# A change to a kernel

A Trainium2 kernel in raw Bass. Each change is traced through the code before it is run; then its result is given, and at the end why.

## The inputs

From the reference program:

~~~python
kernel_name = 'mk_seq_postln_d2_jaxref_r8_7caa44'
~~~

The reference program's inputs, by name, type and shape:

~~~text
L0_attn_x: float32 [4, 512, 128]
L0_attn_W_qkv: float32 [128, 384]
L0_attn_b_qkv: float32 [384]
L0_attn_W_out: float32 [128, 128]
L0_attn_b_out: float32 [128]
L0_ffn_w_gate: float32 [16, 128]
L0_ffn_w1_e: float32 [16, 64, 128]
L0_ffn_w3_e: float32 [16, 64, 128]
L0_ffn_w2_e: float32 [16, 128, 64]
L0_ffn_w1_s: float32 [128, 128]
L0_ffn_w3_s: float32 [128, 128]
L0_ffn_w2_s: float32 [128, 128]
L1_attn_Wq: float32 [128, 128]
L1_attn_bq: float32 [128]
L1_attn_Wk: float32 [128, 128]
L1_attn_bk: float32 [128]
L1_attn_Wv: float32 [128, 128]
L1_attn_bv: float32 [128]
L1_attn_Wo: float32 [128, 128]
L1_attn_bo: float32 [128]
L1_attn_random_matrix: float32 [8, 32]
L1_ffn_W: float32 [128, 128]
L1_ffn_b: float32 [128]
L1_ffn_R: float32 [8, 128]
L1_ffn_A: float32 [8, 16, 128]
L1_ffn_B: float32 [8, 128, 16]
~~~

## The kernel

This version passes the check below. Parts that the changes do not touch are left out, as marked.

~~~python
from contextlib import ExitStack
import numpy as np
import concourse.bass as bass
from concourse import mybir
P = 128
F32 = mybir.dt.float32
BF16 = mybir.dt.bfloat16
ALU = mybir.AluOpType
ACT = mybir.ActivationFunctionType
X = mybir.AxisListType.X
NB, T, D = 4, 512, 128
NT = T // P
H, DH = 16, 8
HG = 4
NG = H // HG
GROUPS = NB * NG
KROW = 125
SROW = 72
AHEAD = 2 * HG * NT + 4
START = HG * NT + 10
E0, F0, EP = 16, 64, 8
E1, R1 = 8, 16
M1 = 32
HW = HG * DH
KVW = 2 * DH + 1
OW = HW + HG
LN_EPS = 1e-5
CW = 3
EARLY_BASE = 2
MAX_LATER = 2
TAIL = [("root", 1, 3), ("chunk", 3, 0), ("flush", 3, 0), ("root", 3, 1), ("scale", 3, 1), ("O", 2, 0), ("scale", 1, 3),
# ... lines 32 to 38 left out
SLOTS = (("load", 1, "any", 0, 0), ("heads", -1, "any", 0, 1), ("heads", -1, "any", 1, 3), ("load", 1, "any", 1, 5),
# ... lines 40 to 47 left out
LAST_SLOTS = ((0, "gate", 0), (16, "combine", 0), (17, "gate", 1), (29, "combine", 1))
FIRST = ((0, "gate", 2, 0), (1, "heads", 3, 0), (2, "heads", 3, 1), (3, "heads", 3, 2), (4, "heads", 3, 3),
         (6, "attnT", 3, 0), (6, "proj", 3, 0), (8, "norm", 3, 0), (8, "combine", 2, 0), (11, "resT", 3, 0),
         (11, "gate", 3, 0), (21, "combine", 3, 0))
TAIL_BANK = {("O", 2): 4, ("x2T", 3): 4, ("AT", 2): 5, ("kp", 3): 4, ("Y1", 2): 6, ("qp", 3): 4, ("V", 3): 5, ("KV", 3): 1,
             ("KT", 3): 5, ("O", 3): 1, ("x3T", 2): 4, ("lg", 2): 4, ("la", 2): 0, ("AT", 3): 7, ("Y1", 3): 3, ("ghT", 2): 4,
             ("x3T", 3): 3, ("base", 2): 7, ("lg", 3): 5, ("la", 3): 0, ("base", 3): 6, ("ghT", 3): 4}
STEPS = ((0, "chunk", 0), (1, "norm1", 0), (4, "x2T", 0), (4, "kp", 0), (4, "V", 0), (4, "qp", 0), (5, "K", 0), (5, "K", 1),
         (6, "K", 2), (6, "K", 3), (7, "Q", 0), (7, "Q", 1), (7, "KV", 0), (8, "Q", 2), (8, "Q", 3), (8, "KT", 0),
         (9, "O", 0), (9, "O", 1), (10, "AT", 0), (11, "Y1", 0), (12, "norm2", 0), (13, "x3T", 0), (14, "la", 0),
         (14, "lg", 0), (16, "ghT", 0), (17, "Y2", 0), (18, "norm3", 0))
WARM = {("x2T", 3): 2, ("x3T", 3): 13, ("ghT", 3): 2, ("O", 3): 4, ("AT", 3): 3, ("KT", 3): 1}
EARLY = dict(w_kq=4 * D, b_rope=4, cos=T, sin=T, w_v=D, ident=P, bv_row=D)
LATE = dict(w_out=D, bout_row=D, wg=E0, reset16=NT * E0, reset8=NT * E1, w1=E0 * F0, w3=E0 * F0, w2=EP * D, w1s=D, w3s=D, w2s=D,
            wq1=D, wk1=D, wv1=D, wo1=D, rbd=H * M1, bq_col=1, bk_col=1, bv1_row=D, bo1_row=D, mask=HW,
            lr=E1, la=E1 * R1, lw=D, lb=D, lb_row=D)
def columns(widths):
    at, out = 0, {}
    for name, n in widths.items():
        out[name] = (at, at + n)
        at += n
    return out, at
EARLY_AT, EARLY_N = columns(EARLY)
LATE_AT, LATE_N = columns(LATE)
LATE_FIRST = LATE_AT["reset8"][1]
LATE_PIECES = 8
def program(nc, x_in, xT_in, early_in, late_in, identb_in, ones_in, stack_dram, w_dram, out):
    with ExitStack() as ctx:
        def sb(name, shape, dt=F32):
            return ctx.enter_context(nc.sbuf_tensor(name, shape, dt))
        def sem(name):
            return ctx.enter_context(nc.semaphore(name))
        early = sb("early", [P, EARLY_N])
        late = sb("late", [P, LATE_N])
        c_ = {k: early[:, a:b] for k, (a, b) in EARLY_AT.items()}
        c_.update({k: late[:, a:b] for k, (a, b) in LATE_AT.items()})
        ident = c_["ident"]
        identb = sb("identb", [P, P], BF16)
        xT = sb("xT", [P, NB * T])
        res = sb("res", [P, NB * NT, D])
        z = sb("z", [P, 3, NT, D])
        rot = sb("rot", [P, 4, T])
        parts = sb("parts", [P, 2, 3, T], BF16)
        QS = [sb(f"QS{i}", [P, H, T], BF16) for i in range(2)]
        KS = [sb(f"KS{i}", [P, H, T], BF16) for i in range(2)]
        VA = [sb(f"VA{i}", [P, NT, H, 32]) for i in range(2)]
        probs = sb("probs", [P, 2, HG, T])
        OU = sb("OU", [P, 2, NG, T])
# ... lines 96 to 107 left out
        plus1 = sb("plus1", [P, 1])
# ... lines 109 to 116 left out
        VK = sb("VK", [P, NT, 2 * NG, KVW])
        kvt = sb("kvt", [P, P])
        KVB = sb("KVB", [P, NG, OW])
# ... lines 120 to 128 left out
        QF = A1.rearrange("p (i c t) -> p i c t", i=2, c=NT)
        KF = B1[:, 0:4 * T].rearrange("p (n f) -> p n f", n=NT)
# ... lines 131 to 136 left out
        psum = ctx.enter_context(nc.psum_tensor("psum", [P, 8, 512], F32))
        ps = [psum[:, i, :] for i in range(8)]
        x_ld, rope_ld, table_ld, early_ld, late0_ld, late_ld, ones_ld, init_pool, init_dve, vsum_done = (
            sem(n) for n in ("x_ld", "rope_ld", "table_ld", "early_ld", "late0_ld", "late_ld", "ones_ld", "init_pool",
                             "init_dve", "vsum_done"))
        warm_set, pad_pool, pad_dve = (sem(n) for n in ("warm_set", "pad_pool", "pad_dve"))
        res_ld = [sem(f"res_ld{b}") for b in range(NB)]
        sm_full, sm_free, s_full, exp_done, pv_done, o_evac = (
            sem(n) for n in ("sm_full", "sm_free", "s_full", "exp_done", "pv_done", "o_evac"))
        ps_full = [sem(f"ps_full{i}") for i in range(8)]
        rot0_done, rot_done, v_done, maxq_done, maxp_done, identb_ld = (
            sem(n) for n in ("rot0_done", "rot_done", "v_done", "maxq_done", "maxp_done", "identb_ld"))
        split_done = [sem(f"split_done{i}") for i in range(2)]
        parts_st = [sem(f"parts_st{i}") for i in range(2)]
        qk_ld = [[sem(f"qk_ld{i}_{g}") for g in range(NG)] for i in range(2)]
        maxrow_ld = [sem(f"maxrow_ld{i}") for i in range(2)]
        attn_done, attnT_done, resT_done, x2T_done, x3T_done = (
            sem(n) for n in ("attn_done", "attnT_done", "resT_done", "x2T_done", "x3T_done"))
        sum_done = [sem(f"sum_done{k}") for k in range(4)]
        stat_done = [sem(f"stat_done{k}") for k in range(4)]
# ... lines 157 to 162 left out
        dve_chain, pool_chain = (sem(n) for n in ("dve_chain", "pool_chain"))
# ... lines 164 to 168 left out
        MISC = 7
        HALVES = GROUPS * NT * 2
        SCORES = GROUPS * NT * HG
        PAIRS = EP + 1
        last = NB - 1
        ropes = [("rope", 0, m) for m in range(4)] + [("rope", 1, m) for m in (0, 2)]
        RAMP = AHEAD - START
        def maxima_at(w):
            return 2 + (w % 2 == 0 and w // 2 < RAMP)
        def maxima_until(w):
            return START + 2 * (w + 1) + min(w // 2 + 1, RAMP)
        slots = [[] for _ in range(HALVES)]
        for G in range(1, GROUPS):
# ... lines 182 to 191 left out
        for at, kind, b in LAST_SLOTS:
            slots[32 * last + at].append((kind, b, 0))
        beside = [[] for _ in range(NB * PAIRS + 21)]
        for at, kind, b, i in FIRST:
# ... lines 196 to 252 left out
        def features_of(b):
            return 4 * b + (2 if b == last else 4)
        def two_banks(u):
            return psum[:, turn[u][0]:turn[u][0] + 2, :]
        def sm_bank(u):
            return ps[(4, 5, 0, 1, 2, 3)[u % 6] if u < HG * NT else 3 + u % 3]
        def bank_of(u):
            return ps[turn[u][0]]
        def wait_free(eng, u):
            bank, n = turn[u]
            if n:
                eng.wait_ge(*read_out(uses[bank][n - 1]))
        def wait_full(eng, u):
            bank, n = turn[u]
            eng.wait_ge(ps_full[bank], n + 1 - sum(v[0] == "y_e" for v in uses[bank][:n]))
        def fullness(u):
            return ps_full[turn[u][0]]
        block = ctx.enter_context(nc.Block())
        @block.sync
        def _(sp):
            sp.dma_start(xT[:, 0:T], xT_in[:, 0:T]).then_inc(rope_ld, 16)
            for a, z_, done in (("w_kq", "w_kq", rope_ld), ("b_rope", "sin", table_ld), ("w_v", "bv_row", early_ld)):
                cols = slice(EARLY_AT[a][0], EARLY_AT[z_][1])
                sp.dma_start(early[:, cols], early_in[:, cols]).then_inc(done, 16)
            sp.dma_start(xT[:, T:2 * T], xT_in[:, T:2 * T]).then_inc(x_ld, 16)
            def store_part(b, i, p):
                sp.wait_ge(split_done[i], 3 * b + p + 1)
                rows_ = stack_dram[b, i].rearrange("(x y d) h t -> x y d h t", x=3, y=3)
                rows_ = rows_[p] if i == 0 else rows_[:, p]
                sp.dma_start(rows_.rearrange("c d h t -> (d h) c t"),
                             parts[:, i, p, :].unsqueeze(1).to_broadcast([P, 3, T])).then_inc(parts_st[i], 16)
            def load_stack(b, g, i):
                sp.wait_ge(parts_st[i], 48 * (b + 1))
                if b < 2 and g == 0:
                    if i:
                        sp.wait_ge(*((pad_pool, 3) if b else (pad_dve, 1)))
                    else:
                        sp.wait_ge(pad_pool, b + 1)
                if b >= 2:
                    sp.wait_ge(s_full, NG * HG * NT * (b - 2) + HG * NT * (g + 1))
                h0, h1 = HG * g, HG * (g + 1)
                sp.dma_start((KS, QS)[i][b % 2][0:SROW, h0:h1, :], stack_dram[b, i, :, h0:h1, :])\
                    .then_inc(qk_ld[b % 2][g], 16)
            def load_max(G):
                sp.wait_ge(maxp_done, G + 1)
                g = G % NG
                dst = QS[(G // NG) % 2][KROW:KROW + 3, HG * g:HG * (g + 1), :]
                sp.dma_start(dst.rearrange("i h (q t) -> i (h q) t", q=NT), maxp[:, G % 2, :])\
                    .then_inc(maxrow_ld[G % 2], 16)
            def load_res(b):
                sp.dma_start(res[:, b * NT:(b + 1) * NT, :], x_in[b * T:(b + 1) * T, :].rearrange("(n p) d -> p n d", p=P))\
                    .then_inc(res_ld[b], 16)
            def load_late(j):
                if j == 0:
                    sp.dma_start(late[:, 0:LATE_FIRST], late_in[:, 0:LATE_FIRST]).then_inc(late0_ld, 16)
                    return
                n = LATE_N - LATE_FIRST
                c0, c1 = (LATE_FIRST + n * (j - 1 + k) // LATE_PIECES for k in range(2))
                sp.dma_start(late[:, c0:c1], late_in[:, c0:c1]).then_inc(late_ld, 16)
            def store_weights(b):
                sp.wait_ge(wT_done, b + 1)
                sp.dma_start(w_dram[b], wT[:, :].unsqueeze(1).to_broadcast([E0, 8, T])).then_inc(w_st, 16)
            def load_weights(j):
                b, p = divmod(j, EP)
                if p == 0:
                    sp.wait_ge(w_st, 16 * (b + 1))
                if j >= CW:
                    b0, p0 = divmod(j - CW, EP)
                    sp.wait_ge(hid_done, b0 * PAIRS + p0 + 1)
                src = w_dram[b, 2 * p:2 * p + 2].rearrange("e r t -> (e r) t").unsqueeze(1).to_broadcast([16, 8, T])
                sp.dma_start(cw[:, j % CW, :], src).then_inc(cw_ld[j % CW], 16)
            sp.dma_start(identb[:, :], identb_in).then_inc(identb_ld, 16)
            for i in range(2):
                sp.wait_ge(pad_pool, i + 1)
                sp.dma_start(KS[i][KROW:KROW + 3, :, :], ones_in).then_inc(ones_ld, 16)
            for p in range(3):
                for i in range(2):
                    store_part(0, i, p)
            for g in range(NG):
                for i in range(2):
                    load_stack(0, g, i)
            sp.dma_start(xT[:, 2 * T:], xT_in[:, 2 * T:]).then_inc(x_ld, 16)
            load_max(0)
            for i in range(2):
                for p in range(3):
# ... lines 338 to 359 left out
            for b in range(NB):
                sp.wait_ge(res_done[3], b + 1)
                sp.dma_start(out[b * T:(b + 1) * T, :].rearrange("(n p) d -> p n d", p=P),
                             outb[:, b * NT:(b + 1) * NT, :]).then_inc(stored, 16)
            sp.wait_ge(stored, 16 * NB)
        @block.gpsimd
        def _(pool):
            n = [0]
            def link(ins):
                n[0] += 1
                ins.then_inc(pool_chain, 1)
                pool.wait_ge(pool_chain, n[0])
            def tt(o, a, b, op):
                return nc.gpsimd.tensor_tensor(out=o, in0=a, in1=b, op=op)
            def rope_split(b, i):
                v = rot[:, 2 * i, :]
                pool.wait_ge(rot_done, 2 * (b - 1) + i + 1)
                pool.wait_ge(parts_st[i], 48 * b)
                link(tt(v, v, c_["cos"], ALU.mult))
                link(tt(rot[:, 2 * i + 1, :], rot[:, 2 * i + 1, :], c_["sin"], ALU.mult))
                link(tt(v, v, rot[:, 2 * i + 1, :], ALU.add))
                nc.gpsimd.tensor_scalar(parts[:, i, 0, :], v, 1.0, None, ALU.mult).then_inc(split_done[i], 1)
            def rest_split(b, i):
                v = rot[:, 2 * i, :]
                pool.wait_ge(split_done[i], 3 * b + 1)
                link(tt(v, v, parts[:, i, 0, :], ALU.subtract))
                nc.gpsimd.tensor_scalar(parts[:, i, 1, :], v, 1.0, None, ALU.mult).then_inc(split_done[i], 1)
                pool.wait_ge(split_done[i], 3 * b + 2)
                tt(parts[:, i, 2, :], v, parts[:, i, 1, :], ALU.subtract).then_inc(split_done[i], 1)
            def deviation(k, b):
                pool.wait_ge(stat_done[k], b + 1)
                link(nc.gpsimd.tensor_scalar(var[:, b, :], mv[:, b, :, 1], LN_EPS, None, ALU.add))
                tt(rstd[:, b, :], var[:, b, :], minus_half[:, :], ALU.pow).then_inc(rstd_done[k], 1)
            def add_row(name, k, b):
                v = res[:, b * NT:(b + 1) * NT, :]
                tt(v, v, c_[name].unsqueeze(1).to_broadcast([P, NT, D]), ALU.add).then_inc(bias_done[k], 1)
            def beside_pool(kind, a, m):
                if kind == "rope" and m % 2 == 0 and a:
                    rope_split(a, m // 2)
                if kind == "split":
                    rest_split(a, m)
                if kind == "dev" or kind == "norm" and a == last:
                    deviation(0, a)
                if kind == "root":
                    deviation(m, a)
                if kind == "norm1":
                    deviation(1, a)
                if kind == "norm2":
                    deviation(2, a)
                if kind == "norm3":
                    deviation(3, a)
                if kind == "x2T":
                    pool.wait_ge(x2T_done, a + 1)
                    add_row("bo1_row", 2, a)
                if kind == "x3T":
                    pool.wait_ge(x3T_done, a + 1)
                    add_row("lb_row", 3, a)
            link(nc.gpsimd.memset(minus_half[:, :], -0.5))
            nc.gpsimd.memset(warm_in[:, :], 0.0).then_inc(warm_set, 1)
            pool.wait_ge(warm_set, 1)
            for i, v in enumerate((B0, B1)):
                nc.gpsimd.memset(v[P // 2:P, :], 0.0).then_inc(pad_pool, 1)
                pool.wait_ge(pad_pool, i + 1)
            for i in range(2):
                link(nc.gpsimd.memset(VA[i][:, :, :, DH + 1:], 0.0))
                nc.gpsimd.memset(VA[i][:, :, :, DH:DH + 1], 1.0).then_inc(init_pool, 1)
                pool.wait_ge(init_pool, i + 1)
            nc.gpsimd.memset(VK[:, :, :, :], 1.0).then_inc(init_pool, 1)
            pool.wait_ge(init_pool, 3)
            link(nc.gpsimd.memset(ones_b[:, :], 1.0))
            link(nc.gpsimd.memset(minus1[:, :], -1.0))
            nc.gpsimd.memset(share_b[:, :], 1.0 / P).then_inc(init_pool, 1)
            pool.wait_ge(init_pool, 4)
            nc.gpsimd.memset(A1[P // 2:P, :], 0.0).then_inc(pad_pool, 1)
            pool.wait_ge(pad_pool, 3)
            pool.wait_ge(table_ld, 16)
            for i in range(2):
                beside_pool("rope", 1, 2 * i)
                beside_pool("split", 1, i)
            for w in range(HALVES):
                for s in slots[w]:
                    beside_pool(*s)
                if w % 32 == 27:
                    pool.wait_ge(late0_ld, 16)
                    pool.wait_ge(res_ld[w // 32], 16)
                    add_row("bout_row", 0, w // 32)
            for one in beside + [layer2]:
# ... lines 447 to 449 left out
        def _(pe):
            mm = nc.tensor.matmul
            tr = nc.tensor.transpose
            def scores_for_max(u):
                G, i = divmod(u, HG * NT)
                b, h, qt = G // NG, HG * (G % NG) + i // NT, i % NT
                if i == 0:
                    pe.wait_ge(qk_ld[b % 2][G % NG], 32 * (b // 2 + 1))
                if G == 0 and u >= 6:
                    pe.wait_ge(sm_free, u - 5)
                if G:
                    pe.wait_ge(sm_free, {16: 13, 17: 14, 18: 12}[u] if u < HG * NT + 3 else u - 2)
                mm(sm_bank(u)[:, :], QS[b % 2][0:KROW, h, qt * P:(qt + 1) * P], KS[b % 2][0:KROW, h, :],
                   start=True, stop=True).then_inc(sm_full, 1)
            def scores(v):
                n, j = divmod(v, HG)
# ... lines 466 to 475 left out
                mm(ps[v % 3][:, :], KS[b % 2][0:KROW + 3, h, kt * P:(kt + 1) * P], QS[b % 2][0:KROW + 3, h, :],
                   start=True, stop=True).then_inc(s_full, 1)
            def values(n):
                G, kt = divmod(n, NT)
# ... lines 480 to 486 left out
                for j in range(HG):
                    h = HG * (G % NG) + j
                    last_ = mm(ps[6][32 * j:32 * j + 32, :], VA[b % 2][:, kt, h, :], probs[:, n % 2, j, :],
                               start=(kt == 0), stop=(kt == NT - 1), tile_position=(0, 32 * j), skip_group_check=True)
                last_.then_inc(pv_done, 1)
            def base_layer(b):
                for t in range(NT):
                    n = b * T + t * P
                    mm(bank_of(("Y2", b, 0))[:, t * P:(t + 1) * P], xT[:, n:n + P], c_["lw"], start=(t == 0), stop=False,
                       skip_group_check=True)
            def plus_one(kind, b):
                pe.wait_ge(init_pool, 4)
                for i in range(4):
                    wait_free(pe, (kind, b, i))
                    mm(bank_of((kind, b, i))[:, :], ones_b[:, :], share_b[:, :], start=True, stop=False, skip_group_check=True)
            def beside_pe(kind, b, m):
# ... lines 503 to 519 left out
                def tile_of(t):
                    return xT[:, b * T + t * P:b * T + (t + 1) * P]
                def cols(t, n_=P):
                    return o[:, t * n_:(t + 1) * n_]
# ... lines 524 to 560 left out
                    pe.wait_ge(ghT_done, b + 1)
                if not (kind in ("K", "Q") and b == last or kind == "Y2" and b >= EARLY_BASE):
                    wait_free(pe, u)
                if kind == "rope":
                    if b and m == 0:
                        pe.wait_ge(x_ld, 16 * min(b, 2))
                    last_ = mm(o[:, :], c_["w_kq"][:, m * D:(m + 1) * D], xT[:, b * T:(b + 1) * T], start=True, stop=True)
                if kind == "val":
                    if b == 2:
                        pe.wait_ge(x_ld, 32)
                    for t in range(NT):
                        last_ = mm(cols(t), tile_of(t), c_["w_v"], start=True, stop=True)
                if kind == "max":
# ... lines 574 to 650 left out
                if kind == "Y2":
                    if b < EARLY_BASE:
                        base_layer(b)
                    for t in range(NT):
                        last_ = mm(cols(t), ghT[:, t * P:(t + 1) * P], c_["lb"], start=False, stop=True,
                                   skip_group_check=True)
                last_.then_inc(fullness(u), 1)
            def keep_warm(count, bank=ps[6]):
                for _ in range(count):
                    mm(bank[:, :], warm_in[:, 0:P], warm_in[:, :], start=True, stop=True)
            pe.wait_ge(warm_set, 1)
            keep_warm(11)
            pe.wait_ge(rope_ld, 32)
            for s in ropes[:4]:
                beside_pe(*s)
            pe.wait_ge(early_ld, 16)
            beside_pe("val", 0, 0)
            for s in ropes[4:]:
                beside_pe(*s)
            keep_warm(42)
            pe.wait_ge(rot_done, 2)
            for u in range(HG * NT + 1):
                scores_for_max(u)
                keep_warm(1)
            keep_warm(12)
            beside_pe("max", 0, 0)
# ... lines 677 to 682 left out
            def ahead():
                if u_next[0] < GROUPS * HG * NT:
                    scores_for_max(u_next[0])
                u_next[0] += 1
# ... lines 687 to 698 left out
            def down(i):
                b, p = divmod(i, PAIRS)
                pe.wait_ge(hid_done, i + 1)
                u = ("y_e", b, 0)
                if p == 0:
                    wait_free(pe, u)
                w2 = c_["w2s"] if p == EP else c_["w2"][:, p * D:(p + 1) * D]
                for t in range(NT):
                    last_ = mm(bank_of(u)[:, t * D:(t + 1) * D], hid[:, i % 3, t * P:(t + 1) * P], w2,
                               start=(p == 0 and t == 0), stop=(p == EP and t == NT - 1), skip_group_check=True)
                last_.then_inc(down_done, 1)
# ... lines 710 to 730 left out
        def _(act):
            fn = nc.scalar.activation
            def exps(v):
                n, j = divmod(v, HG)
                act.wait_ge(s_full, v + 1)
                if n >= 2:
                    act.wait_ge(pv_done, n - 1)
                fn(probs[:, n % 2, j, :], ps[v % 3][:, :], ACT.Exp, scale=float(DH) ** -0.5).then_inc(exp_done, 1)
            def outputs(G):
                b = G // NG
                act.wait_ge(pv_done, NT * (G + 1))
                if b >= 2 and G % NG == 0:
                    wait_full(act, ("heads", b - 2, 3))
                fn(OU[:, b % 2, G % NG, :], ps[6][:, :], ACT.Copy).then_inc(o_evac, 1)
            def beside_act(kind, a, m):
                u = (kind, a, m)
                if kind == "max":
                    wait_full(act, u)
                    if a >= 2:
                        act.wait_ge(maxrow_ld[a % 2], 16 * (a // 2))
                    fn(maxp[:, a % 2, :], bank_of(u)[0:3 * HG * NT, 0:P], ACT.Copy).then_inc(maxp_done, 1)
                if kind == "rope" and a:
                    wait_full(act, u)
                    act.wait_ge(split_done[m // 2], 3 * a)
                    fn(rot[:, m, :], bank_of(u)[:, :], ACT.Identity, bias=c_["b_rope"][:, m:m + 1])
                    lo, hi = slice(0, P // 2), slice(P // 2, P)
                    fn(rot[lo, m + 1, :], bank_of(u)[hi, :], ACT.Identity, bias=c_["b_rope"][hi, m:m + 1])
                    fn(rot[hi, m + 1, :], bank_of(u)[lo, :], ACT.Identity, bias=c_["b_rope"][lo, m:m + 1]).then_inc(rot_done, 1)
                if kind == "KV":
                    wait_full(act, u)
                    if a:
                        wait_full(act, ("KT", a - 1, 0))
                    fn(kvt[:, :], bank_of(u)[:, 0:P], ACT.Copy).then_inc(kvt_done, 1)
                if kind in ("attnT", "AT"):
                    wait_full(act, u)
# ... lines 766 to 769 left out
                    if kind == "attnT" and a:
                        wait_full(act, ("proj", a - 1, 0))
                    fn(attnT[:, :], bank_of(u)[:, :], ACT.Copy).then_inc(attnT_done, 1)
                if kind in ("resT", "x2T", "x3T"):
                    wait_full(act, u)
# ... lines 775 to 778 left out
                if kind == "gate":
                    wait_full(act, u)
                    if a:
                        act.wait_ge(wfin_done, a)
                    fn(rt[:, 0, :], bank_of(u)[:, 0:NT * E0], ACT.Exp, scale=-1.0).then_inc(expneg_done, 1)
                if kind == "combine":
                    wait_full(act, u)
                    if a:
                        act.wait_ge(w_st, 16 * a)
                    fn(wT[:, :], bank_of(u)[0:E0, :], ACT.Copy, scale=0.5).then_inc(wT_done, 1)
                if kind == "kp":
                    wait_full(act, u)
# ... lines 791 to 804 left out
                elif kind == "K":
# ... lines 806 to 809 left out
                    fn(ek_[:, i % 2, :], bank_of(u)[:, :], ACT.Exp)
                    fn(kone[:, i % 2, :], bank_of(u)[:, :], ACT.Identity, bias=plus1[:, 0:1]).then_inc(expk_done, 1)
                if kind == "Q" and a == last:
                    wait_full(act, u)
                    wait_full(act, (kind, a, m + 1))
                    if m == 0:
                        act.wait_ge(qf_done, 4 * a)
                    fn((eq_, qone)[m // 2], two_banks(u), ACT.Exp, bias=minus1[:, 0:1]).then_inc(expq_done, 1)
                elif kind == "Q":
                    i = 4 * a + m
# ... lines 820 to 822 left out
                    fn(eq_[:, i % 2, :], bank_of(u)[:, :], ACT.Exp)
                    fn(qone[:, i % 2, :], bank_of(u)[:, :], ACT.Identity, bias=plus1[:, 0:1]).then_inc(expq_done, 1)
                if kind == "lg":
                    act.wait_ge(lsub_done, a + 1)
                    fn(rl[:, 1, :], rl[:, 0, :], ACT.Exp).then_inc(lexp_done, 1)
                if kind == "la":
                    wait_full(act, u)
                    if a:
                        wait_full(act, ("ghT", a - 1, 0))
                    fn(gh.rearrange("p n d -> p (n d)"), bank_of(u)[:, :], ACT.Copy).then_inc(lh_done, 1)
                if kind == "ghT":
                    wait_full(act, u)
                    if a:
                        wait_full(act, ("Y2", a - 1, 0))
                    fn(ghT[:, :], bank_of(u)[:, :], ACT.Copy).then_inc(ghT_done, 1)
            act.wait_ge(init_dve, 1)
            fn(rt[:, 23, 0:1], plus1[:, 0:1], ACT.Exp)
            for p in range(2):
                for i in range(2):
                    act.wait_ge(vsum_done, 2 * p + i + 1)
                    fn(parts[:, i, p, :], rot[:, 2 * i, :], ACT.Copy).then_inc(split_done[i], 1)
            for s in ropes[4:]:
                beside_act(*s)
            beside_act("max", 0, 0)
            for v in range(4):
                exps(v)
            for n in range(HALVES // 2):
                for j in range(HG):
# ... lines 851 to 857 left out
            for i in range(NB * PAIRS):
                u = ("gate_e", i, 0)
                wait_full(act, u)
                if i >= 2:
                    act.wait_ge(hid_done, i - 1)
                fn(gate_s[:, i % 2, :], bank_of(u)[:, :], ACT.Tanh, scale=0.5).then_inc(tanh_done, 1)
                for s in beside[i]:
                    beside_act(*s)
# ... lines 866 to 868 left out
        def _(dve):
            V = nc.vector
            n = [0]
            def link(ins):
                n[0] += 1
                ins.then_inc(dve_chain, 1)
                dve.wait_ge(dve_chain, n[0])
            def after(ins):
                n[0] += 1
                at = n[0]
                ins.then_inc(dve_chain, 1)
                yield
                dve.wait_ge(dve_chain, at)
            urgent, routing = [], []
            def step(count):
                for _ in range(count):
                    while urgent or routing:
                        chain = urgent or routing
                        if next(chain[0], "end") != "end":
                            break
                        chain.pop(0)
            def finish(everything=False):
                while urgent or everything and routing:
                    step(1)
            def tt(o, a, b, op):
                return V.tensor_tensor(out=o, in0=a, in1=b, op=op)
            def r3(k, e, tile=rt):
                return tile[:, k, 0:NT * e].rearrange("p (t e) -> p t e", e=e)
            def z_of(k, b):
                return z[:, 2 if k == 1 else b % 2, :, :]
            def add_residual(k, b, y):
                dve.wait_ge(*((res_done[0] if k == 1 else bias_done[k]), b + 1))
                if k == 0 and b >= 2:
                    dve.wait_ge(res_done[0], b - 1)
                if k == 1 and b:
                    dve.wait_ge(res_done[1], b)
                if k == 2:
                    dve.wait_ge(*((res_done[3], b - 1) if b >= 2 else (res_done[0], b + 3)))
                if k == 3:
                    dve.wait_ge(res_done[2], b + 1)
                tt(z_of(k, b), y.rearrange("p (t d) -> p t d", d=D), res[:, b * NT:(b + 1) * NT, :], ALU.add)\
                    .then_inc(sum_done[k], 1)
# ... lines 911 to 925 left out
            def normalise(k, b):
                dve.wait_ge(rstd_done[k], b + 1)
                target = outb if k == 3 else res
                for t in range(NT):
                    ins = V.tensor_scalar(target[:, b * NT + t, :], z_of(k, b)[:, t, :], mv[:, b, t, 0:1],
                                          rstd[:, b, t:t + 1], ALU.subtract, ALU.mult)
                    if t == NT - 1:
                        ins.then_inc(res_done[k], 1)
                    yield
            def chosen(tile, vals, k, e, at, floor):
                rest, sel = r3(at + 1, e, tile), r3(at, e, tile)
                for t in range(NT):
                    ins = V.max(top8[:, t, 8 - k:16 - k], vals[:, t, :])
                yield from after(ins)
                for t in range(NT):
                    ins = V.match_replace(out=rest[:, t, :], in_to_replace=top8[:, t, 0:8], in_values=vals[:, t, :],
                                          imm_value=floor)
                yield from after(ins)
                yield from after(tt(sel, vals, rest, ALU.is_gt))
# ... lines 945 to 979 left out
            def lora_gates(b):
# ... lines 981 to 998 left out
                v = gh.rearrange("p n (e r) -> p n e r", r=R1)
                tt(v, v, gate8[:, :, :].unsqueeze(3).to_broadcast([P, NT, E1, R1]), ALU.mult).then_inc(gh_done, 1)
                yield
            def reduce_scores(u):
                G, i = divmod(u, HG * NT)
                dve.wait_ge(sm_full, u + 1)
                if i == 0 and G >= 4:
                    dve.wait_ge(maxq_done, G - 3)
                V.tensor_reduce(out=negmax[:, G % 4, i:i + 1], in_=sm_bank(u)[:, :], axis=X, op=ALU.max,
                                negate=True).then_inc(sm_free, 1)
            def split_max(G):
                dve.wait_ge(sm_free, HG * NT * (G + 1))
                if G >= 2:
                    wait_full(dve, ("max", G - 2, 0))
                v, r, o = negmax[:, G % 4, :], maxrem[:, G % 2, :], maxq[:, G % 2, :, :]
                yield from after(V.tensor_copy(o[:, 0, :], v))
                yield from after(tt(r, v, o[:, 0, :], ALU.subtract))
                yield from after(V.tensor_copy(o[:, 1, :], r))
                tt(o[:, 2, :], r, o[:, 1, :], ALU.subtract).then_inc(maxq_done, 1)
                yield
            def beside_dve(kind, a, m):
                u = (kind, a, m)
                if kind == "maxq":
                    urgent.insert(0, split_max(a))
# ... lines 1023 to 1029 left out
                if kind == "heads":
# ... lines 1031 to 1035 left out
                    tt(attn[:, a % 2, m, :].rearrange("p (h d) -> p h d", d=DH), v[:, :, 0:DH],
                       rden[:, m, :].unsqueeze(2).to_broadcast([P, H, DH]), ALU.mult).then_inc(attn_done, 1)
                if kind in ("proj", "Y1", "Y2"):
                    wait_full(dve, u)
# ... lines 1040 to 1094 left out
                if kind == "KT":
# ... lines 1096 to 1101 left out
                    tt(KVB[:, :, 0:HW].rearrange("p c (r k) -> p c r k", r=2),
                       kv[:, :, 0:2 * DH].unsqueeze(2).to_broadcast([P, NG, 2, 2 * DH]),
                       c_["mask"].rearrange("p (r k) -> p r k", r=2).unsqueeze(1).to_broadcast([P, NG, 2, 2 * DH]),
                       ALU.mult).then_inc(kvb_done, 1)
                    step(8)
                if kind == "O":
# ... lines 1108 to 1114 left out
                    tt(attn[:, a % 2, 2 * m:2 * m + 2, :].rearrange("p t (c h d) -> p (t c) h d", h=HG, d=DH),
                       v[:, :, 0:HW].rearrange("p g (h d) -> p g h d", d=DH),
                       inv.unsqueeze(3).to_broadcast([P, 2 * NG, HG, DH]), ALU.mult).then_inc(attn_done, 1)
                    step(4)
                if kind == "lg":
# ... lines 1120 to 1122 left out
                    link(V.tensor_reduce(out=mx, in_=lg, axis=X, op=ALU.max))
                    tt(r3(0, E1, rl), lg, mx.unsqueeze(2).to_broadcast([P, NT, E1]), ALU.subtract).then_inc(lsub_done, 1)
                    routing.append(lora_gates(a))
            V.memset(plus1[:, :], 1.0).then_inc(init_dve, 1)
            V.memset(A0[P // 2:P, :], 0.0).then_inc(pad_dve, 1)
            dve.wait_ge(pad_dve, 1)
            dve.wait_ge(table_ld, 16)
            for i in range(2):
                for m in (2 * i, 2 * i + 1):
                    wait_full(dve, ("rope", 0, m))
                    V.scalar_tensor_tensor(out=rot[:, m, :], in0=ps[m][:, :], scalar=c_["b_rope"][:, m:m + 1],
                                           in1=c_["cos"] if m % 2 == 0 else c_["sin"],
                                           op0=ALU.add, op1=ALU.mult).then_inc(rot0_done, 1)
                dve.wait_ge(rot0_done, 2 * i + 2)
                tt(rot[:, 2 * i, :], rot[:, 2 * i, :], rot[:, 2 * i + 1, :], ALU.add).then_inc(vsum_done, 1)
            for i in range(2):
                dve.wait_ge(split_done[i], 1)
                tt(rot[:, 2 * i, :], rot[:, 2 * i, :], parts[:, i, 0, :], ALU.subtract).then_inc(vsum_done, 1)
            for i in range(2):
                dve.wait_ge(split_done[i], 2)
                tt(parts[:, i, 2, :], rot[:, 2 * i, :], parts[:, i, 1, :], ALU.subtract).then_inc(split_done[i], 1)
            dve.wait_ge(early_ld, 16)
            beside_dve("val", 0, 0)
            for u in range(START):
# ... lines 1147 to 1161 left out
            for i in range(NB * PAIRS):
# ... lines 1163 to 1173 left out
                if p == EP:
                    V.scalar_tensor_tensor(out=hid[:, i % 3, :], in0=h_, scalar=0.5, in1=bank_of(u)[:, :],
                                           op0=ALU.mult, op1=ALU.mult).then_inc(hid_done, 1)
                else:
                    tt(prod[:, i % 2, :], h_, bank_of(u)[:, :], ALU.mult).then_inc(prod_done, 1)
                    step(2)
                    dve.wait_ge(prod_done, b * EP + p + 1)
                    j = b * EP + p
                    dve.wait_ge(cw_ld[j % CW], 16 * (j // CW + 1))
                    tt(hid[:, i % 3, :], prod[:, i % 2, :], cw[:, j % CW, :], ALU.mult).then_inc(hid_done, 1)
                step(3)
                for s in beside[i]:
# ... lines 1186 to 1189 left out
def rows(v):
    return np.broadcast_to(np.asarray(v)[None, :], (P, v.shape[0]))
def kernel(**inputs):
    import concourse.bacc as bacc
    from concourse.bass_utils import run_bass_kernel_spmd as run
    import ml_dtypes
    a = {k: np.asarray(v) for k, v in inputs.items()}
    x = a["L0_attn_x"].reshape(NB * T, D)
    f = np.arange(D)
    order = f % H * DH + f // H
    partner = f % H * DH + (f // H + DH // 2) % DH
    d = f // H
    w, bq = a["L0_attn_W_qkv"], a["L0_attn_b_qkv"]
    wq, wk, wv = w[:, :D], w[:, D:2 * D], w[:, 2 * D:]
    b_q, b_k = bq[:D], bq[D:2 * D]
    inv = (1.0 / np.float32(10000.0) ** (np.arange(0, DH, 2, dtype=np.float32) / np.float32(DH))).astype(np.float32)
    ang = (np.arange(T, dtype=np.float32)[None, :] * inv[d % (DH // 2)][:, None]).astype(np.float64)
    sign = np.where(d < DH // 2, -1.0, 1.0)[:, None]
    early = dict(w_kq=np.concatenate([wk[:, order], wk[:, partner], wq[:, order], wq[:, partner]], 1), w_v=wv,
                 b_rope=np.stack([b_k[order], b_k[partner], b_q[order], b_q[partner]], 1),
                 cos=np.cos(ang).astype(np.float32), sin=(np.sin(ang) * sign).astype(np.float32),
                 ident=np.eye(P, dtype=np.float32), bv_row=rows(bq[2 * D:]))
    r = a["L1_attn_random_matrix"]
    rbd = np.zeros((D, H * M1), np.float32)
    for h in range(H):
        rbd[h * DH:(h + 1) * DH, h * M1:(h + 1) * M1] = r
    mask = np.zeros((P, HW), np.float32)
    for h in range(HG):
        mask[h * M1:(h + 1) * M1, h * DH:(h + 1) * DH] = 1.0
    def reset(e):
        v = np.ones((P, NT, e), np.float32)
        v[:, :, 0] = 0.0
        return v.reshape(P, NT * e)
    w2 = a["L0_ffn_w2_e"].transpose(0, 2, 1).reshape(EP, 2 * F0, D).transpose(1, 0, 2).reshape(P, EP * D)
    late = dict(w_out=a["L0_attn_W_out"], bout_row=rows(a["L0_attn_b_out"]), wg=a["L0_ffn_w_gate"].T,
                w1=a["L0_ffn_w1_e"].reshape(E0 * F0, D).T, w3=a["L0_ffn_w3_e"].reshape(E0 * F0, D).T, w2=w2,
                w1s=a["L0_ffn_w1_s"].T, w3s=a["L0_ffn_w3_s"].T, w2s=a["L0_ffn_w2_s"].T, reset16=reset(E0),
                wq1=a["L1_attn_Wq"], wk1=a["L1_attn_Wk"], wv1=a["L1_attn_Wv"], wo1=a["L1_attn_Wo"], rbd=rbd,
                bq_col=a["L1_attn_bq"][:, None], bk_col=a["L1_attn_bk"][:, None],
                bv1_row=rows(a["L1_attn_bv"]), bo1_row=rows(a["L1_attn_bo"]), mask=mask,
                lr=a["L1_ffn_R"].T, la=a["L1_ffn_A"].reshape(E1 * R1, D).T, lw=a["L1_ffn_W"].T,
                lb=a["L1_ffn_B"].transpose(0, 2, 1).reshape(E1 * R1, D), lb_row=rows(a["L1_ffn_b"]), reset8=reset(E1))
    bf = ml_dtypes.bfloat16
    arrays = {
        "in_x": np.ascontiguousarray(x), "in_xT": np.ascontiguousarray(x.T),
        "in_early": np.ascontiguousarray(np.concatenate([early[k] for k in EARLY], 1)),
        "in_late": np.ascontiguousarray(np.concatenate([late[k] for k in LATE], 1)),
        "in_identb": np.eye(P).astype(bf),
        "in_ones": np.ones((3, H, T), bf),
    }
    nc = bacc.Bacc("TRN2", target_bir_lowering=False, num_devices=1)
    args = [nc.dram_tensor(k, v.shape, mybir.dt.from_np(v.dtype), kind="ExternalInput").ap() for k, v in arrays.items()]
    stack_dram = nc.dram_tensor("stack_dram", (NB, 2, 9 * DH, H, T), BF16, kind="Internal").ap()
    w_dram = nc.dram_tensor("w_dram", (NB, E0, 8, T), F32, kind="Internal").ap()
    out = nc.dram_tensor("out_y", (NB * T, D), F32, kind="ExternalOutput").ap()
# ... lines 1245 to 1248 left out
~~~

## The check

Each version is built for the chip and then run in the instruction-level simulator with its race detector on. The run must end, and the outputs must be finite and agree with the reference within bounds. A version can fail by a data race, a semaphore race, a deadlock, NaN or inf, wrong values, a read of memory that it has not written, or a refusal by the build. The simulator fills memory that was never written with NaN and refuses most reads of bytes that still belong to an earlier tile.

## Change 1, to the kernel above

~~~diff
--- before.py
+++ after.py
@@ -57,7 +57,8 @@
          (9, "O", 0), (9, "O", 1), (10, "AT", 0), (11, "Y1", 0), (12, "norm2", 0), (13, "x3T", 0), (14, "la", 0),
          (14, "lg", 0), (16, "ghT", 0), (17, "Y2", 0), (18, "norm3", 0))
 WARM = {("x2T", 3): 2, ("x3T", 3): 13, ("ghT", 3): 2, ("O", 3): 4, ("AT", 3): 3, ("KT", 3): 1}
-EARLY = dict(w_kq=4 * D, b_rope=4, cos=T, sin=T, w_v=D, ident=P, bv_row=D)
+BEGIN = dict(w_kq0=4 * D, b_rope0=4, cos0=T, sin0=T)
+EARLY = dict(w_v=D, ident=P, bv_row=D, w_kq=2 * D, b_rope=2, cos=T, sin=T)
 LATE = dict(w_out=D, bout_row=D, wg=E0, reset16=NT * E0, reset8=NT * E1, w1=E0 * F0, w3=E0 * F0, w2=EP * D, w1s=D, w3s=D, w2s=D,
             wq1=D, wk1=D, wv1=D, wo1=D, rbd=H * M1, bq_col=1, bk_col=1, bv1_row=D, bo1_row=D, mask=HW,
             lr=E1, la=E1 * R1, lw=D, lb=D, lb_row=D)
@@ -67,11 +68,12 @@
         out[name] = (at, at + n)
         at += n
     return out, at
+BEGIN_AT, BEGIN_N = columns(BEGIN)
 EARLY_AT, EARLY_N = columns(EARLY)
 LATE_AT, LATE_N = columns(LATE)
 LATE_FIRST = LATE_AT["reset8"][1]
 LATE_PIECES = 8
-def program(nc, x_in, xT_in, early_in, late_in, identb_in, ones_in, stack_dram, w_dram, out):
+def program(nc, x_in, xT_in, begin_in, early_in, late_in, identb_in, ones_in, stack_dram, w_dram, out):
     with ExitStack() as ctx:
         def sb(name, shape, dt=F32):
             return ctx.enter_context(nc.sbuf_tensor(name, shape, dt))
@@ -81,6 +83,8 @@
         late = sb("late", [P, LATE_N])
         c_ = {k: early[:, a:b] for k, (a, b) in EARLY_AT.items()}
         c_.update({k: late[:, a:b] for k, (a, b) in LATE_AT.items()})
+        begin = late[:, LATE_N - BEGIN_N:LATE_N]
+        c_.update({k: begin[:, a:b] for k, (a, b) in BEGIN_AT.items()})
         ident = c_["ident"]
         identb = sb("identb", [P, P], BF16)
         xT = sb("xT", [P, NB * T])
@@ -147,6 +151,7 @@
         rot0_done, rot_done, v_done, maxq_done, maxp_done, identb_ld = (
             sem(n) for n in ("rot0_done", "rot_done", "v_done", "maxq_done", "maxp_done", "identb_ld"))
         split_done = [sem(f"split_done{i}") for i in range(2)]
+        first_ld, rest_ld = sem("first_ld"), sem("rest_ld")
         parts_st = [sem(f"parts_st{i}") for i in range(2)]
         qk_ld = [[sem(f"qk_ld{i}_{g}") for g in range(NG)] for i in range(2)]
         maxrow_ld = [sem(f"maxrow_ld{i}") for i in range(2)]
@@ -271,10 +276,13 @@
         @block.sync
         def _(sp):
             sp.dma_start(xT[:, 0:T], xT_in[:, 0:T]).then_inc(rope_ld, 16)
-            for a, z_, done in (("w_kq", "w_kq", rope_ld), ("b_rope", "sin", table_ld), ("w_v", "bv_row", early_ld)):
-                cols = slice(EARLY_AT[a][0], EARLY_AT[z_][1])
-                sp.dma_start(early[:, cols], early_in[:, cols]).then_inc(done, 16)
+            n = 4 * D
+            sp.dma_start(begin[:, 0:n], begin_in[:, 0:n]).then_inc(rope_ld, 16)
+            sp.dma_start(begin[:, n:], begin_in[:, n:]).then_inc(table_ld, 16)
+            n = EARLY_AT["bv_row"][1]
+            sp.dma_start(early[:, 0:n], early_in[:, 0:n]).then_inc(early_ld, 16)
             sp.dma_start(xT[:, T:2 * T], xT_in[:, T:2 * T]).then_inc(x_ld, 16)
+            sp.dma_start(early[:, n:], early_in[:, n:]).then_inc(rest_ld, 16)
             def store_part(b, i, p):
                 sp.wait_ge(split_done[i], 3 * b + p + 1)
                 rows_ = stack_dram[b, i].rearrange("(x y d) h t -> x y d h t", x=3, y=3)
@@ -283,7 +291,7 @@
                              parts[:, i, p, :].unsqueeze(1).to_broadcast([P, 3, T])).then_inc(parts_st[i], 16)
             def load_stack(b, g, i):
                 sp.wait_ge(parts_st[i], 48 * (b + 1))
-                if b < 2 and g == 0:
+                if b == 0 and g == 1 or b == 1 and g == 0:
                     if i:
                         sp.wait_ge(*((pad_pool, 3) if b else (pad_dve, 1)))
                     else:
@@ -291,8 +299,18 @@
                 if b >= 2:
                     sp.wait_ge(s_full, NG * HG * NT * (b - 2) + HG * NT * (g + 1))
                 h0, h1 = HG * g, HG * (g + 1)
-                sp.dma_start((KS, QS)[i][b % 2][0:SROW, h0:h1, :], stack_dram[b, i, :, h0:h1, :])\
-                    .then_inc(qk_ld[b % 2][g], 16)
+                if b:
+                    src = stack_dram[b, i, :, h0:h1, :]
+                else:
+                    src = stack_dram[b, i].rearrange("(r d) h t -> r (d h) t", d=DH)[:, HW * g:HW * (g + 1), :]
+                    src = src.rearrange("r (d k) t -> r d (k t)", k=HG)
+                sp.dma_start((KS, QS)[i][b % 2][0:SROW, h0:h1, :], src).then_inc(qk_ld[b % 2][g], 16)
+            def first_heads(p):
+                sp.wait_ge(split_done[0], p + 1)
+                sp.wait_ge(pad_pool, 1)
+                for y in range(3):
+                    at = 3 * DH * p + DH * y
+                    sp.dma_start(KS[0][at:at + DH, 0:HG, :], parts[0:HW, 0, p, :]).then_inc(first_ld, 16)
             def load_max(G):
                 sp.wait_ge(maxp_done, G + 1)
                 g = G % NG
@@ -306,6 +324,8 @@
                 if j == 0:
                     sp.dma_start(late[:, 0:LATE_FIRST], late_in[:, 0:LATE_FIRST]).then_inc(late0_ld, 16)
                     return
+                if j == 1:
+                    sp.wait_ge(rot0_done, 4)
                 n = LATE_N - LATE_FIRST
                 c0, c1 = (LATE_FIRST + n * (j - 1 + k) // LATE_PIECES for k in range(2))
                 sp.dma_start(late[:, c0:c1], late_in[:, c0:c1]).then_inc(late_ld, 16)
@@ -326,9 +346,10 @@
                 sp.wait_ge(pad_pool, i + 1)
                 sp.dma_start(KS[i][KROW:KROW + 3, :, :], ones_in).then_inc(ones_ld, 16)
             for p in range(3):
+                first_heads(p)
                 for i in range(2):
                     store_part(0, i, p)
-            for g in range(NG):
+            for g in range(1, NG):
                 for i in range(2):
                     load_stack(0, g, i)
             sp.dma_start(xT[:, 2 * T:], xT_in[:, 2 * T:]).then_inc(x_ld, 16)
@@ -432,7 +453,7 @@
             pool.wait_ge(init_pool, 4)
             nc.gpsimd.memset(A1[P // 2:P, :], 0.0).then_inc(pad_pool, 1)
             pool.wait_ge(pad_pool, 3)
-            pool.wait_ge(table_ld, 16)
+            pool.wait_ge(rest_ld, 16)
             for i in range(2):
                 beside_pool("rope", 1, 2 * i)
                 beside_pool("split", 1, i)
@@ -454,7 +475,10 @@
                 G, i = divmod(u, HG * NT)
                 b, h, qt = G // NG, HG * (G % NG) + i // NT, i % NT
                 if i == 0:
-                    pe.wait_ge(qk_ld[b % 2][G % NG], 32 * (b // 2 + 1))
+                    if G:
+                        pe.wait_ge(qk_ld[b % 2][G % NG], 32 * (b // 2 + (G % (2 * NG) > 0)))
+                    else:
+                        pe.wait_ge(first_ld, 16 * 18)
                 if G == 0 and u >= 6:
                     pe.wait_ge(sm_free, u - 5)
                 if G:
@@ -564,7 +588,9 @@
                 if kind == "rope":
                     if b and m == 0:
                         pe.wait_ge(x_ld, 16 * min(b, 2))
-                    last_ = mm(o[:, :], c_["w_kq"][:, m * D:(m + 1) * D], xT[:, b * T:(b + 1) * T], start=True, stop=True)
+                        pe.wait_ge(rest_ld, 16)
+                    w_ = c_["w_kq"][:, m // 2 * D:(m // 2 + 1) * D] if b else c_["w_kq0"][:, m * D:(m + 1) * D]
+                    last_ = mm(o[:, :], w_, xT[:, b * T:(b + 1) * T], start=True, stop=True)
                 if kind == "val":
                     if b == 2:
                         pe.wait_ge(x_ld, 32)
@@ -667,7 +693,7 @@
             beside_pe("val", 0, 0)
             for s in ropes[4:]:
                 beside_pe(*s)
-            keep_warm(42)
+            keep_warm(28)
             pe.wait_ge(rot_done, 2)
             for u in range(HG * NT + 1):
                 scores_for_max(u)
@@ -751,11 +777,12 @@
                     fn(maxp[:, a % 2, :], bank_of(u)[0:3 * HG * NT, 0:P], ACT.Copy).then_inc(maxp_done, 1)
                 if kind == "rope" and a:
                     wait_full(act, u)
+                    act.wait_ge(rest_ld, 16)
                     act.wait_ge(split_done[m // 2], 3 * a)
-                    fn(rot[:, m, :], bank_of(u)[:, :], ACT.Identity, bias=c_["b_rope"][:, m:m + 1])
+                    fn(rot[:, m, :], bank_of(u)[:, :], ACT.Identity, bias=c_["b_rope"][:, m // 2:m // 2 + 1])
                     lo, hi = slice(0, P // 2), slice(P // 2, P)
-                    fn(rot[lo, m + 1, :], bank_of(u)[hi, :], ACT.Identity, bias=c_["b_rope"][hi, m:m + 1])
-                    fn(rot[hi, m + 1, :], bank_of(u)[lo, :], ACT.Identity, bias=c_["b_rope"][lo, m:m + 1]).then_inc(rot_done, 1)
+                    fn(rot[lo, m + 1, :], bank_of(u)[hi, :], ACT.Identity, bias=c_["b_rope"][hi, m // 2:m // 2 + 1])
+                    fn(rot[hi, m + 1, :], bank_of(u)[lo, :], ACT.Identity, bias=c_["b_rope"][lo, m // 2:m // 2 + 1]).then_inc(rot_done, 1)
                 if kind == "KV":
                     wait_full(act, u)
                     if a:
@@ -837,10 +864,18 @@
                     fn(ghT[:, :], bank_of(u)[:, :], ACT.Copy).then_inc(ghT_done, 1)
             act.wait_ge(init_dve, 1)
             fn(rt[:, 23, 0:1], plus1[:, 0:1], ACT.Exp)
+            def first_heads(p):
+                act.wait_ge(split_done[1], p + 1)
+                for x in range(3):
+                    at = 3 * DH * x + DH * p
+                    act.dma_start(QS[0][at:at + DH, 0:HG, :], parts[0:HW, 1, p, :]).then_inc(first_ld, 16)
+            act.wait_ge(pad_dve, 1)
             for p in range(2):
                 for i in range(2):
                     act.wait_ge(vsum_done, 2 * p + i + 1)
                     fn(parts[:, i, p, :], rot[:, 2 * i, :], ACT.Copy).then_inc(split_done[i], 1)
+                first_heads(p)
+            first_heads(2)
             for s in ropes[4:]:
                 beside_act(*s)
             beside_act("max", 0, 0)
@@ -1011,9 +1046,9 @@
                 if G >= 2:
                     wait_full(dve, ("max", G - 2, 0))
                 v, r, o = negmax[:, G % 4, :], maxrem[:, G % 2, :], maxq[:, G % 2, :, :]
-                yield from after(V.tensor_copy(o[:, 0, :], v))
+                yield from after(tt(o[:, 0, :], v, plus1[:, 0:1].to_broadcast([P, HG * NT]), ALU.mult))
                 yield from after(tt(r, v, o[:, 0, :], ALU.subtract))
-                yield from after(V.tensor_copy(o[:, 1, :], r))
+                yield from after(tt(o[:, 1, :], r, plus1[:, 0:1].to_broadcast([P, HG * NT]), ALU.mult))
                 tt(o[:, 2, :], r, o[:, 1, :], ALU.subtract).then_inc(maxq_done, 1)
                 yield
             def beside_dve(kind, a, m):
@@ -1130,8 +1165,8 @@
             for i in range(2):
                 for m in (2 * i, 2 * i + 1):
                     wait_full(dve, ("rope", 0, m))
-                    V.scalar_tensor_tensor(out=rot[:, m, :], in0=ps[m][:, :], scalar=c_["b_rope"][:, m:m + 1],
-                                           in1=c_["cos"] if m % 2 == 0 else c_["sin"],
+                    V.scalar_tensor_tensor(out=rot[:, m, :], in0=ps[m][:, :], scalar=c_["b_rope0"][:, m:m + 1],
+                                           in1=c_["cos0" if m % 2 == 0 else "sin0"],
                                            op0=ALU.add, op1=ALU.mult).then_inc(rot0_done, 1)
                 dve.wait_ge(rot0_done, 2 * i + 2)
                 tt(rot[:, 2 * i, :], rot[:, 2 * i, :], rot[:, 2 * i + 1, :], ALU.add).then_inc(vsum_done, 1)
@@ -1197,7 +1232,6 @@
     x = a["L0_attn_x"].reshape(NB * T, D)
     f = np.arange(D)
     order = f % H * DH + f // H
-    partner = f % H * DH + (f // H + DH // 2) % DH
     d = f // H
     w, bq = a["L0_attn_W_qkv"], a["L0_attn_b_qkv"]
     wq, wk, wv = w[:, :D], w[:, D:2 * D], w[:, 2 * D:]
@@ -1205,9 +1239,15 @@
     inv = (1.0 / np.float32(10000.0) ** (np.arange(0, DH, 2, dtype=np.float32) / np.float32(DH))).astype(np.float32)
     ang = (np.arange(T, dtype=np.float32)[None, :] * inv[d % (DH // 2)][:, None]).astype(np.float64)
     sign = np.where(d < DH // 2, -1.0, 1.0)[:, None]
-    early = dict(w_kq=np.concatenate([wk[:, order], wk[:, partner], wq[:, order], wq[:, partner]], 1), w_v=wv,
-                 b_rope=np.stack([b_k[order], b_k[partner], b_q[order], b_q[partner]], 1),
-                 cos=np.cos(ang).astype(np.float32), sin=(np.sin(ang) * sign).astype(np.float32),
+    cos, sin = np.cos(ang).astype(np.float32), (np.sin(ang) * sign).astype(np.float32)
+    d0 = f % HW // HG
+    head0 = f // HW * HG + f % HG
+    order0, partner0 = head0 * DH + d0, head0 * DH + (d0 + DH // 2) % DH
+    begin = dict(w_kq0=np.concatenate([wk[:, order0], wk[:, partner0], wq[:, order0], wq[:, partner0]], 1),
+                 b_rope0=np.stack([b_k[order0], b_k[partner0], b_q[order0], b_q[partner0]], 1),
+                 cos0=cos[d0 * H], sin0=sin[d0 * H])
+    early = dict(w_kq=np.concatenate([wk[:, order], wq[:, order]], 1), w_v=wv, b_rope=np.stack([b_k[order], b_q[order]], 1),
+                 cos=cos, sin=sin,
                  ident=np.eye(P, dtype=np.float32), bv_row=rows(bq[2 * D:]))
     r = a["L1_attn_random_matrix"]
     rbd = np.zeros((D, H * M1), np.float32)
@@ -1232,6 +1272,7 @@
     bf = ml_dtypes.bfloat16
     arrays = {
         "in_x": np.ascontiguousarray(x), "in_xT": np.ascontiguousarray(x.T),
+        "in_begin": np.ascontiguousarray(np.concatenate([begin[k] for k in BEGIN], 1)),
         "in_early": np.ascontiguousarray(np.concatenate([early[k] for k in EARLY], 1)),
         "in_late": np.ascontiguousarray(np.concatenate([late[k] for k in LATE], 1)),
         "in_identb": np.eye(P).astype(bf),
~~~

### Trace

1. Hunks in diff order.
   - Constants: `BEGIN` (w_kq0, b_rope0, cos0, sin0) is added; `EARLY` is reordered, with w_kq cut to 2*D and b_rope to 2.
   - `begin` becomes a view of the last BEGIN_N columns of `late`.
   - New semaphores are `first_ld` and `rest_ld`.
   - SP: the first loads are split four ways, and `early[:, n:]` counts on `rest_ld`.
   - `load_stack`: pad waits move to g == 1 for b == 0, and the DRAM view for b == 0 is new.
   - SP `first_heads(p)`: three DMAs from `parts[0:HW, 0, p, :]` to `KS[0]`.
   - `load_late(1)` waits on `rot0_done`. The load loop for batch 0 starts at g = 1.
   - Pool waits on `rest_ld` instead of `table_ld`.
   - PE: `scores_for_max` waits, the rope weights and the warm count change.
   - ACT: rope bias columns are m // 2, with a `rest_ld` wait; its own `first_heads` fills `QS[0]`.
   - DVE: two copies in `split_max` become multiplications by `plus1`; batch 0 rope uses b_rope0, cos0 and sin0.
   - Host: permuted batch 0 tables, and `in_begin`.

2. Does `begin` collide with loads of `late`? BEGIN_N = 512+4+512+512 = 1540. LATE_FIRST = 128+128+16+64+32 = 368. The remainder is 3072+384+512+256+2+256+32+8+512 = 5034, so LATE_N = 5402 and `begin` starts at 3862. `load_late(0)` covers 0 to 368 and misses it. Later pieces follow `sp.wait_ge(rot0_done, 4)` on SP. DVE makes those four increments after reading b_rope0, cos0 and sin0, each behind `wait_full(dve, ("rope", 0, m))`, so the matmuls reading w_kq0 have finished. PE waited for rope_ld 32 and DVE for table_ld 16, which also orders the two DMA writes. The overlay is ordered, provided the hidden calls take j in increasing order.

3. Are the permuted tables consistent? For column f, d0 = f % 32 // 4 and head0 = f // 32 * 4 + f % 4, so f = 32g + 4d + k. Column 0 is d 0 of head 0; column 37 is g 1, d 1, k 1; column 127 is d 7 of head 15. The partner shifts d by 4 modulo 8. `cos[d0 * H]` picks a row whose `f // H` equals d0, sign included. Batches from 1 on keep the old order, in which the half swap of 64 partitions is a shift of 4 in d. Their weights and biases use m // 2 with m = 0 and 2, giving K and Q. This agrees.

4. Are the two batch 0 paths equal in element order? `first_heads` reads partitions 0 to 31, ordered (d, k), into [8, 4, T], the same flat order. The sizes match at 32*T, and `load_max` already pairs (3,16,128) with a (48,128) source. K's part p goes to rows 24p+8y, for every y; Q's goes to 24x+8p, for every x. That matches `rows_[p]` and `rows_[:, p]`. For g = 1 the DRAM view is 9 by columns 32 to 63 by T, then (9, 8, 4T), flattening to the destination's (72, 4, T). The SBUF side keeps partitions in dim 0. The values are right.

5. Semaphore counts. `first_ld`: 9 DMAs from SP and 9 from ACT give 18*16 = 288, the value waited for, so partial counts cannot satisfy it. `qk_ld[0][0]` loses batch 0. G=1 gives 32; G=4 gives 32; G=8 gives 1+0, so 32; G=9 gives 64; G=12 gives 64; G=15 gives 64. All match the number of loads. Whether `scores` also waits on qk_ld lies in left-out lines.

6. Deadlock? ACT's p=0 pass needs vsum_done 1 and 2 from DVE; `first_heads(0)` needs split_done[1] 1, which ACT itself made. Pass p=1 needs vsum_done 3 and 4, which DVE makes after split_done 1. `first_heads(2)` needs split_done[1] 3, made by DVE after count 2. SP asks the same of split_done[0]. No cycle appears.

7. Padding. SP waits `pad_pool` 1 before filling rows 64 to 71 of KS[0]; ACT waits `pad_dve` 1 before QS[0]. In the old pairing those are the buffers' semaphores. Groups 1 to 3 inherit them at g == 1. Batch 2's reload of group 0 waits for `s_full`, behind PE's wait on `first_ld`.

8. `plus1` in `split_max`: DVE's memset raises `init_dve`, and DVE does not wait on it. ACT does, before raising split_done, and DVE waits for split_done; so the memset is ordered before this read. `[P, 1]` broadcast to [P, 16] is an ordinary VectorE input.

9. New readers of `parts`: who holds off their overwriting? The next writer is Pool, `rope_split(1, i)`: `pool.wait_ge(rot_done, 2 * (b - 1) + i + 1)`, `pool.wait_ge(parts_st[i], 48 * b)`, then `nc.gpsimd.tensor_scalar(parts[:, i, 0, :], ...)`. parts_st[i] = 48 counts the three stores to DRAM, formerly the only DMA readers. The new DMAs count on `first_ld`. Does some path carry `first_ld` to Pool?

10. For i = 1 the reader is `act.dma_start(QS[0][at:at + DH, 0:HG, :], parts[0:HW, 1, p, :])`, on ACT's queue. Pool needs rot_done 2 and parts_st[1] 48. rot_done is raised by ACT's rope activations, after ACT has issued the nine DMAs; their own waits are wait_full of the rope, rest_ld and split_done 3. None waits for the DMAs. The rope matmuls precede the only wait on `first_ld`: PE runs `ropes[4:]`, then `pe.wait_ge(rot_done, 2)`, then `scores_for_max(0)` with `pe.wait_ge(first_ld, 16 * 18)`. So PE's wait comes after rot_done, and Pool waits on nothing PE makes after it.

11. Could the stores stand in for it? They run on SP's queue. The Trainium skill's page on DMA bandwidth and descriptors says that issue order does not give completion order, and that each DMA's own semaphore is what shows it finished. A store from SP therefore says nothing about a read queued from ACT. Pool's writes of `parts[:, 1, 0, :]`, then in `rest_split(1, 1)` of slots 1 and 2, are unordered with the ACT reads of those slots on partitions 0 to 31.

12. For i = 0 the first_heads reads share SP's queue, ahead of the stores. The same page allows that a later descriptor's completion implies an earlier one's read on that engine and queue, so this half may be covered; it is weaker than the ACT half.

13. Remaining places. w_v, ident and bv_row are still behind early_ld. Pool's cos and sin, PE's w_kq and ACT's b_rope for b = 1 all wait for rest_ld 16, and `early` shrinks. Host order x, xT, begin, early matches the signature. These close.

14. Weighing: layout, counts, the `late` overlay and progress hold in the printed lines. What remains is a write-after-read hazard on `parts[0:32, 1, :, :]`: ACT-queue DMA reads counted only on `first_ld`, against Pool writes for batch 1 that wait only for `parts_st` and `rot_done`. In time the DMAs probably finish well before the writes, so values would likely survive, but a detector that goes by ordering should report it. The forecast is a data race.

Verdict before the run: it fails with a data race (chance of passing: 25 in 100).

### Result

The version failed with a data race.

~~~text
RaceCondition: Single-core race (core 0)
WRITE(parts) without proper synchronization with prior op READ(parts) that updates first_ld to 96, but this WRITE only waited on first_ld >= 0. The prior op is SDMA packets on HWDGE queue of Activation (qActDynamicHW) engines 0,1,2,3,4,5,6,7 (#2 on engine 0).
Prior Instruction I-3271 : ACT DMACopy out=[dt.bfloat16@QS0_set+393216:[[8192, 8], [512, 4], [1, 512]]] in=[dt.bfloat16@parts_set+1536:[[3072, 32], [1, 1], [1, 512]]] queue=qActDynamicHW mode=Copy oob_is_err=True cce_op=AluOpType.bypass single_packet=False ant_dge_precooked=False  update:S[first_ld]+=16
Current Instruction I-387 :  PL TensorScalarPtr wait:S[pool_chain]>=12 out=[dt.bfloat16@parts_set+1536:[[3072, 128], [1, 512]]] in=[dt.float32@rot_set+1024:[[2048, 128], [1, 512]], 1] op0=AluOpType.mult reverse0=False op1=AluOpType.bypass reverse1=False apply_transpose=False is_tensor_scalar_addr=False is_scalar_tensor_tensor=False is_tensor_tensor_scan=False negate_second_output=False  update:S[split_done1]++1
~~~

## Trying a fix

Step 10 found it. I-3271 is ACT's `first_heads(0)` at x = 2: source offset 1536 is `parts[:, 1, 0, :]`, destination row 48, `first_ld` 96. I-387 is Pool's `rope_split(1, 1)` write. Pool must wait for all 18 increments, 288, before either slot set.

~~~diff
--- before.py
+++ after.py
@@ -397,4 +397,6 @@
                 pool.wait_ge(rot_done, 2 * (b - 1) + i + 1)
                 pool.wait_ge(parts_st[i], 48 * b)
+                if b == 1:
+                    pool.wait_ge(first_ld, 16 * 18)
                 link(tt(v, v, c_["cos"], ALU.mult))
                 link(tt(rot[:, 2 * i + 1, :], rot[:, 2 * i + 1, :], c_["sin"], ALU.mult))
~~~

At 288 all nine SP and nine ACT reads are complete, and every batch 1 write of `parts` follows in Pool's order, `rest_split` included. The eighteen DMAs need only `split_done` from ACT and DVE plus pads raised earlier, so no cycle appears; no increment follows 288. The remaining risk is a second fault that the race hid, such as one in the `late` overlay or a left-out reader of `qk_ld`. Chance of passing: 84 in 100.

The patched version passed the check.

The pass confirms that no race, deadlock or wrong value is left in the simulator; the patched version was not run on a chip. The wait cures the ACT half. "before either slot set" overstates it: for i = 0 the later SP stores already order the reads, so that wait is extra and gives up Pool's freedom to start batch 1's K before ACT's reads end. No other printed place needs mending.

## Why change 1 failed

The deciding rule comes from the Trainium skill's page on DMA bandwidth and descriptors: issue order does not order completion across DMAs, and a DMA's own full completion count shows that it is done. The counts of stores on SP's queue do not show that reads on ACT's queue are done. Before the change, the three SP stores that `parts_st[i]` counts were the only DMA readers of `parts[:, i]`, so Pool's wait for 48 protected it. The change adds nine reads of `parts[0:32, 1]` on ACT's queue that count on `first_ld` alone, and nothing orders Pool's batch 1 writes after them. A chip has the same unordered read and write, so a late DMA read could take the overwritten values there too.

The trace in hindsight. The forecast was right, and steps 9 to 11 decided it.

Step 2 is false in its sum: "3072+384+512+256+2+256+32+8+512" takes rbd as 256, but `H*M1` is 16*32 = 512. The remainder is 5290, not "5034"; LATE_N is 5658, not "5402"; `begin` starts at 4118, not "3862". It still lies beyond 368, so its conclusion holds.

Step 7 rests on left-out lines for which buffers alias A0, A1, B0 and B1, and step 2 on the hidden `load_late` calls; the patched version's pass supports both.

Step 12's doubt about i = 0 can be settled. Each `first_heads` DMA writes 8 partitions and so runs on 8 engines, and the 128-partition stores that follow on the same queue run on all 16. Within one ring a later packet's write comes after an earlier packet's read, so the full count of `parts_st[0]` covers those reads.

To carry over. When a change adds DMA readers of a reused buffer on a new semaphore or another queue, check that the next writer is ordered after those reads, since the old readers' count need not include them. The new semaphore's full count does this, waited for directly or through another wait. For readers on the same queue, so does the full count of a later DMA that runs on all of their engines.
